# Two layers: gated causal attention, then bidirectional Mamba, each with routed experts

A Trainium2 kernel in raw Bass, and a series of changes to it. Each change is traced through the code, then its result is given.

The kernel is written with explicit engine programs and semaphores, one block per phase. PSUM is used as eight banks, and `Jobs` gives every PE job a bank and a place in that bank's order. PE adds to `bank_full` when a job is written, and its reader adds to `bank_done` when it is taken. The second layer runs `setup` once on the vector engine, with matching activations on the scalar engine, then `NT` chunks of the two scan directions, then a `last` loop over the batch. Further semaphores such as `setup_ready`, `pool1` and `ss_ready` order SBUF tensors between the engines and, for `pool1`, within Pool; the last two are waited for with counts computed from the loop index.

## The inputs

The reference program's inputs, by name, type and shape:

~~~text
L0_attn_x: float32 [2, 1024, 128]
L0_attn_w_qkv: float32 [128, 3072]
L0_attn_w_gate: float32 [128, 1024]
L0_attn_w_out: float32 [1024, 128]
L0_ffn_Wg: float32 [8, 128]
L0_ffn_bg: float32 [8]
L0_ffn_bias: float32 [8]
L0_ffn_W1: float32 [8, 512, 128]
L0_ffn_b1: float32 [8, 512]
L0_ffn_W2: float32 [8, 128, 512]
L0_ffn_b2: float32 [8, 128]
L0_ffn_Ws1: float32 [512, 128]
L0_ffn_bs1: float32 [512]
L0_ffn_Ws2: float32 [128, 512]
L0_ffn_bs2: float32 [128]
L1_attn_f_in_w: float32 [644, 128]
L1_attn_f_conv_w: float32 [384, 4]
L1_attn_f_conv_b: float32 [384]
L1_attn_f_dt_bias: float32 [4]
L1_attn_f_A_log: float32 [4]
L1_attn_f_Dp: float32 [4]
L1_attn_f_norm_w: float32 [256]
L1_attn_f_out_w: float32 [128, 256]
L1_attn_b_in_w: float32 [644, 128]
L1_attn_b_conv_w: float32 [384, 4]
L1_attn_b_conv_b: float32 [384]
L1_attn_b_dt_bias: float32 [4]
L1_attn_b_A_log: float32 [4]
L1_attn_b_Dp: float32 [4]
L1_attn_b_norm_w: float32 [256]
L1_attn_b_out_w: float32 [128, 256]
L1_ffn_W_router: float32 [128, 4]
L1_ffn_W1: float32 [4, 128, 512]
L1_ffn_b1: float32 [4, 512]
L1_ffn_Wo: float32 [512, 128]
L1_ffn_bo: float32 [128]
L1_ffn_ln_gamma: float32 [128]
L1_ffn_ln_beta: float32 [128]
~~~

## The kernel

This version passes the check below. Parts that the changes do not touch are left out, as marked.

~~~python
from contextlib import ExitStack
import concourse.bass as bass
from concourse import mybir
F32 = mybir.dt.float32
ALU = mybir.AluOpType
ACT = mybir.ActivationFunctionType
AX = mybir.AxisListType
P = 128
B, T, D = 2, 1024, 128
NT = T // P
GT = 4
GW = GT * P
NG = NT // GT
H, HD = 16, 64
NP = H // 2
E0, HT = 8, 4
HA = HD + 1
E1 = 4
MH, MN = 4, 64
DI = MH * 64
TAP = 4
CW = P + TAP - 1
NB = 8
HUGE = 2.0 ** 64
class Jobs:
# ... lines 26 to 30 left out
    def bank(self, name):
        return self.at[name] % NB
    def count(self, name, it, before=0):
        k = self.bank(name)
        return it * self.per[k] + (self.base[k] + self.at[name] // NB + 1 - before * self.per[k])
    def after(self, iterations):
        return [b + iterations * n for b, n in zip(self.base, self.per)]
def attention_jobs():
# ... lines 39 to 56 left out
def mamba_jobs():
# ... lines 58 to 66 left out
    names += [("yT", d) for d in range(2)]
    return names
def last_jobs():
    names = []
    for u in range(NG):
        names += [("ohT", u)] + [("mask", u, e) for e in range(E1)]
        names += [("sT", u)] + [("h", u, i) for i in range(HT)]
        names += [("s", u), ("ffn", u)]
    return names
def mean_and_variance(dve, stats, mean, part, var_eps, eps, then):
    even, odd = stats[:, :, 1], stats[:, :, 4]
    dve.tensor_tensor(part[:, 0, :], even, odd, ALU.subtract)
    dve.tensor_tensor(part[:, 1, :], stats[:, :, 2], stats[:, :, 5], ALU.add)
    then(dve.tensor_tensor(mean[:, :], even, odd, ALU.add))
    dve.tensor_tensor(part[:, 0, :], part[:, 0, :], part[:, 0, :], ALU.mult)
    dve.tensor_scalar(mean[:, :], mean[:, :], 0.5, None, ALU.mult)
    then(dve.tensor_scalar(part[:, 1, :], part[:, 1, :], 1.0 / D, eps, ALU.mult, ALU.add))
    return dve.scalar_tensor_tensor(out=var_eps[:, :], in0=part[:, 0, :], scalar=0.25, in1=part[:, 1, :],
                                    op0=ALU.mult, op1=ALU.add)
def build(nc, a, out):
    pairs_ready = NP * NG
    with ExitStack() as ctx:
        def sb(name, *shape, stack=ctx, dt=F32):
            return stack.enter_context(nc.sbuf_tensor(name, list(shape), dt))
        def sem(name):
            return ctx.enter_context(nc.semaphore(name))
        bank = [ctx.enter_context(nc.psum_tensor(f"bank{k}", [P, 512], F32)) for k in range(NB)]
        bank_full = [sem(f"bank_full{k}") for k in range(NB)]
# ... lines 95 to 100 left out
        dtr_all = sb("dtr_all", P, B, NT, MH)
        ident = sb("ident", P, P)
        flip = sb("flip", P, P)
        ident4 = sb("ident4", P, 4, P)
# ... lines 105 to 117 left out
        def awaiting(jobs):
            def await_full(eng, it, *name, before=0):
                eng.wait_ge(bank_full[jobs.bank(name)], jobs.count(name, it, before))
# ... lines 121 to 126 left out
            def psum(*name):
                return bank[jobs.bank(name)]
            def filled(ins, *name):
                ins.then_inc(bank_full[jobs.bank(name)], 1)
            def taken(ins, *name):
                ins.then_inc(bank_done[jobs.bank(name)], 1)
            return await_full, await_done, opened, psum, filled, taken
        with nc.Block() as block:
            @block.gpsimd
            def _(pool):
                pool.memset(ident[:, :], 0.0).then_inc(const_ready, 1)
                pool.memset(flip[:, :], 0.0).then_inc(const_ready, 1)
                pool.memset(causal[:, :], 1.0).then_inc(const_ready, 1)
# ... lines 140 to 157 left out
            def _(sp):
                for k in range(NB):
                    sp.sem_inc(bank_full[k], L0.per[k])
                    sp.sem_inc(bank_done[k], L0.per[k])
                for b in range(B):
                    for u in range(NG):
                        sp.dma_start(x_all[:, b, u * GT:(u + 1) * GT, :],
                                     a["x"][b, u * GW:(u + 1) * GW, :].rearrange("(k p) d -> p k d", p=P)
                                     ).then_inc(w_x, 16)
        with ExitStack() as l0:
            def s0(name, *shape):
                return sb(name, *shape, stack=l0)
            wqkv = s0("wqkv", P, 3 * H * HD)
            wgate = s0("wgate", P, H * HD)
            wout = s0("wout", P, NP, D)
            w1 = s0("w1", P, E0 + 1, 512)
            w2 = s0("w2", P, E0 + 1, HT, D)
            b1 = s0("b1", P, E0 + 1, HT)
            b2 = s0("b2", E0 + 1, D)
            wg = s0("wg", P, E0)
            bg_b = s0("bg_b", P, E0)
            bias_b = s0("bias_b", P, E0)
            xn_g = s0("xn_g", P, GT, D)
            xT_g = s0("xT_g", P, GW)
            stats = s0("stats", P, GT, 6)
            mean = s0("mean", P, GT)
            part = s0("part", P, 2, GT)
            vareps = s0("vareps", P, GT)
            rstd = s0("rstd", P, GT)
            logit = s0("logit", P, GT, E0)
            sexp = s0("sexp", P, GT, E0)
            score = s0("score", P, GT, E0)
            gt3 = s0("gt3", P, GT, E0, E0)
            eq3 = s0("eq3", P, GT, E0, E0)
            rank = s0("rank", P, GT, E0)
            w9 = s0("w9", P, GT, E0 + 1)
# ... lines 194 to 222 left out
            MW = 64
            with nc.Block() as block:
# ... lines 225 to 392 left out
                def _(act):
                    def layer(b):
                        for u in range(NG):
                            await_full(act, b, "xT", u)
                            taken(act.activation(xT_g[:, :], psum("xT", u)[:, :], ACT.Copy), "xT", u)
                            await_done(act, b, "router", u)
                            act.activation(sexp[:, :, :], logit[:, :, :], ACT.Exp, scale=-1.0).then_inc(sexp_ready, 1)
                            for j in range(2 * NP):
                                await_full(act, b, "qk", u, j)
# ... lines 402 to 444 left out
                            await_done(act, b, "ffn", u, E0)
                            act.activation(th[:, :, :], facc[:, :, :], ACT.Tanh, scale=0.5).then_inc(th_ready, 1)
                            act.wait_ge(pool_copied, b * NG + u)
                            await_full(act, b, "x2f", u)
# ... lines 449 to 454 left out
                def _(pool):
                    def layer(b):
                        for u in range(NG):
                            pool.wait_ge(var_ready, b * NG * 2 + (2 * u + 1))
                            pool.tensor_tensor(rstd[:, :], vareps[:, :], minus_half[:, 0:GT], ALU.pow
                                               ).then_inc(rstd_ready, 1)
                            for p in range(NP):
# ... lines 462 to 470 left out
                                pool.tensor_tensor(og_g[:, :, :], o_g[:, :, :], gate[:, :, p * P:(p + 1) * P],
                                                   ALU.mult).then_inc(og_ready, 1)
                            pool.wait_ge(var_ready, b * NG * 2 + (2 * u + 2))
                            pool.tensor_tensor(rstd[:, :], vareps[:, :], minus_half[:, 0:GT], ALU.pow
                                               ).then_inc(rstd_ready, 1)
                            pool.tensor_copy(x_all[:, b, u * GT:(u + 1) * GT, :], x1_g[:, :, :])
                            pool.wait_ge(xn_ready, b * NG * 2 + (2 * u + 2))
                            pool.tensor_copy(xn2_all[:, b, u * GT:(u + 1) * GT, :], xn2_g[:, :, :])
                            await_done(pool, b, "x2f", u)
                            c0 = TAP - 1 + u * GW
                            pool.tensor_copy(xTf_all[:, b, c0:c0 + GW], x2f_g[:, :])
                            await_done(pool, b, "x2r", u)
                            c0 = TAP - 1 + (NG - 1 - u) * GW
                            pool.tensor_copy(xTr_all[:, b, c0:c0 + GW], x2r_g[:, :]).then_inc(pool_copied, 1)
                    with pool.Fori(0, B) as b:
                        layer(b)
                STEPS = 1 + NG * (2 * 3 + 8 + 2 * NP + 4 * NP + 1)
                @block.vector
                def _(dve):
                    n = [0]
                    def layer(b):
                        def step(ins):
                            ins.then_inc(dve0, 1)
                            n[0] += 1
                            return n[0]
                        def after(count):
                            dve.wait_ge(dve0, b * STEPS + count)
                        def normalised(u, which, src, dst, half):
                            for k in range(GT):
                                m = dve.bn_stats(stats[:, k, :], src(k))
                            after(step(m))
                            mean_and_variance(dve, stats, mean, part, vareps, 1e-5, lambda m: after(step(m))
                                              ).then_inc(var_ready, 1)
                            dve.wait_ge(rstd_ready, b * NG * 2 + (2 * u + 1 + half))
                            for k in range(GT):
                                m = dve.tensor_scalar(dst[:, k, :], src(k), mean[:, k:k + 1], rstd[:, k:k + 1],
                                                      ALU.subtract, ALU.mult)
                            m.then_inc(xn_ready, 1)
                        kvc_zero = step(dve.memset(kvc[:, :, :, :], 0.0))
                        for u in range(NG):
                            normalised(u, "x", lambda k: x_all[:, b, u * GT + k, :], xn_g, 0)
                            await_full(dve, b, "router", u)
                            dve.wait_ge(w_router, 48)
                            lg = psum("router", u)[:, 0:GT * E0].rearrange("t (k e) -> t k e", k=GT)
                            s = step(dve.tensor_tensor(logit[:, :, :], lg, bg_b[:, :].unsqueeze(1).broadcast_to([P, GT, E0]), ALU.add))
                            after(s)
                            taken(dve.tensor_tensor(logit[:, :, :], logit[:, :, :],
                                                    bias_b[:, :].unsqueeze(1).broadcast_to([P, GT, E0]), ALU.add),
                                  "router", u)
                            dve.wait_ge(sexp_ready, b * NG + (u + 1))
                            after(step(dve.tensor_scalar(sexp[:, :, :], sexp[:, :, :], 1.0, None, ALU.add)))
                            after(step(dve.reciprocal(score[:, :, :], sexp[:, :, :])))
                            sj = score[:, :, :].unsqueeze(2).broadcast_to([P, GT, E0, E0])
                            se = score[:, :, :].unsqueeze(3).broadcast_to([P, GT, E0, E0])
                            s = step(dve.tensor_tensor(gt3[:, :, :, :], sj, se, ALU.is_gt))
                            after(step(dve.tensor_tensor(eq3[:, :, :, :], sj, se, ALU.is_equal)))
                            bf = before[:, :, :].rearrange("p e j -> p (e j)").unsqueeze(1).broadcast_to([P, GT, E0 * E0])
# ... lines 528 to 541 left out
                            def ffn_add(e):
# ... lines 543 to 552 left out
                                taken(m, "ffn", u, e)
                            def add_state(p, k, dst, src):
                                i, kk = k // 2, k % 2
                                for hh in range(2):
# ... lines 557 to 629 left out
        with ExitStack() as l1:
            def s1(name, *shape):
                return sb(name, *shape, stack=l1)
# ... lines 633 to 668 left out
            BT = s1("BT", MN, 2, B, P)
            CT = s1("CT", MN, 2, B, P)
# ... lines 671 to 681 left out
            S = s1("S", MN, 2, B, DI)
# ... lines 683 to 692 left out
            xm = s1("xm", P, E1, GW)
            h1T = s1("h1T", P, HT, GW)
            sT = s1("sT", P, GW)
            y_g = s1("y_g", P, GT, D)
            yh_g = s1("yh_g", P, GT, D)
            th1 = s1("th1", P, GT, D)
            sg1 = s1("sg1", P, GT, D)
            out_g = s1("out_g", P, NG, GT, D)
            stats1 = s1("stats1", P, GT, 6)
            mean1 = s1("mean1", P, GT)
            part1 = s1("part1", P, 2, GT)
            ve1 = s1("ve1", P, GT)
            rstd1 = s1("rstd1", P, GT)
            (w_mamba, w_small, w_last, u_ready, u_made, ln_ready, a_ready, dA_ready, dve1, dve2, dve3) = (sem(n) for n in (
                "mamba_w_loaded", "small_w_loaded", "last_w_loaded", "u_ready", "u_made", "ln_ready", "a_ready", "dA_ready",
                "dve1", "dve2", "dve3"))
            (alog_ready, expA_ready, setup_ready, chunk_ready, tap0_ready, conv_ready, bc_ready, xdt_ready, xE_ready, xD_ready,
             prow_ready, S2_ready, yt_ready, yg_ready, ss_ready, rs_ready, yn_ready, pool1) = (sem(n) for n in (
                "alog_ready", "expA_ready", "setup_ready", "chunk_ready", "tap0_ready", "conv_ready", "bc_ready", "xdt_ready", "xE_ready",
                "xD_ready", "prow_ready", "S2_ready", "yt_ready", "yg_ready", "ss_ready", "rs_ready", "yn_ready", "pool1"))
            (oh_ready, ve1_ready, rstd1_ready, g_ready, th1_ready, out_ready) = (sem(n) for n in (
                "oh_ready", "ve1_ready", "rstd1_ready", "g_ready", "th1_ready", "out_ready"))
            out_stored = [sem(f"out_stored{u}") for u in range(NG)]
            full1, done1, opened1, psum1, filled1, taken1 = awaiting(L1)
            full2, done2, opened2, psum2, filled2, taken2 = awaiting(L2)
            heads = lambda ap: ap.rearrange("p b (h i) -> p (b h) i", i=HD)
            per_head = lambda ap: ap.rearrange("p b h -> p (b h)").unsqueeze(2).broadcast_to([ap.shape[0], B * MH, HD])
            with nc.Block() as block:
                @block.sync
                def _(sp):
                    for dst, src in ((inw[:, :, :], "inw"), (convw[:, :, :, :], "convw"), (convb[:, :, :], "convb"),
                                     (zw[:, :, :], "zw"), (outw[:, :, :, :], "outw"), (normw[:, :, :], "normw")):
                        sp.dma_start(dst, a[src]).then_inc(w_mamba, 16)
                    for dst, src in ((dtb, "dt_bias"), (alog, "A_log"), (dskip, "Dp")):
                        sp.dma_start(dst[:, :, :], a[src].partition_broadcast(P)).then_inc(w_small, 16)
                    for dst, src in ((e1w1[:, :, :], "e1w1"), (e1b1[:, :], "e1b1"), (e1wo[:, :, :], "e1wo")):
                        sp.dma_start(dst, a[src]).then_inc(w_last, 16)
                    for dst, src in ((bo_b, "bo"), (gamma_b, "gamma"), (beta_b, "beta")):
                        sp.dma_start(dst[:, :], a[src].partition_broadcast(P)).then_inc(w_last, 16)
                    with sp.Fori(0, B) as b:
                        for u in range(NG):
                            sp.wait_ge(out_ready, b * NG + (u + 1))
                            sp.dma_start(out[bass.ds(b, 1), u * GW:(u + 1) * GW, :].rearrange("o (k p) d -> p (o k) d", p=P),
                                         out_g[:, u, :, :]).then_inc(out_stored[u], 16)
                    for u in range(NG):
                        sp.wait_ge(out_stored[u], 16 * B)
                @block.tensor
                def _(pe):
                    def chunk(c):
                        pe.wait_ge(chunk_ready, c + 1)
                        for d in range(2):
                            for b in range(B):
                                o = opened1(pe, c, "L", d, b)
                                for h in range(MH):
                                    m = pe.transpose(o[:, h * P:(h + 1) * P],
                                                     dAz_c[:, d, b, h:h + 1].broadcast_to([P, P]), ident[:, :])
                                filled1(m, "L", d, b)
                        for d in range(2):
                            for i in range(3):
                                o = opened1(pe, c, "conv", d, i)
                                filled1(pe.matmul(o[:, 0:B * CW], inw[:, d, i * P:(i + 1) * P],
                                                  xc[:, d, :, :].rearrange("p b t -> p (b t)"), start=True, stop=True),
                                        "conv", d, i)
                        for d in range(2):
                            o = opened1(pe, c, "z", d)
                            for b in range(B):
                                m = pe.matmul(o[:, b * DI:(b + 1) * DI], xc[:, d, b, TAP - 1:CW], zw[:, d, :],
                                              start=True, stop=True)
                            filled1(m, "z", d)
                        for d in range(2):
                            o = opened1(pe, c, "P", d)
                            pe.wait_ge(prow_ready, 2 * c + (d + 1))
                            for b in range(B):
                                for h in range(MH):
                                    pe.matmul(o[:, b * MH + h:b * MH + h + 1], Lm[0:1, d, b, h, :], dA_c[0:1, d, b, h:h + 1],
                                              start=True, stop=True)
                            filled1(pe.matmul(o[0:MN, 8:16], ones[0:1, 0:MN], prow[0:1, d, :, :].rearrange("p b h -> p (b h)"),
                                              start=True, stop=True), "P", d)
                        for d in range(2):
                            pe.wait_ge(bc_ready, 2 * c + (d + 1))
                            for b in range(B):
                                o = opened1(pe, c, "tr", d, b)
                                for i in range(2):
                                    pe.transpose(o[:, i * P:(i + 1) * P], xs[:, d, i, b, :], ident[:, :])
                                filled1(pe.transpose(o[:, DI:DI + MN], BT[:, d, b, :], ident[0:MN, 0:MN]), "tr", d, b)
                        for d in range(2):
                            o = opened1(pe, c, "G", d)
                            for b in range(B):
                                m = pe.matmul(o[:, b * P:(b + 1) * P], BT[:, d, b, :], CT[:, d, b, :],
                                              start=True, stop=True)
                            filled1(m, "G", d)
                        for d in range(2):
                            pe.wait_ge(xdt_ready, 2 * c + (d + 1))
                            done1(pe, c, "G", d)
                            if d == 0:
                                pe.wait_ge(setup_ready, 1)
                            done1(pe, c, "S", d, before=1)
                            for b in range(B):
# ... lines 791 to 811 left out
                    def last(b):
                        for u in range(NG):
                            pe.wait_ge(oh_ready, b * NG + (u + 1))
                            o = opened2(pe, b, "ohT", u)
                            for k in range(GT):
                                m = pe.transpose(o[0:E1, k * P:(k + 1) * P], oh_g[:, k, :], ident[:, :])
                            filled2(m, "ohT", u)
                            for e in range(E1):
                                o = opened2(pe, b, "mask", u, e)
                                for k in range(GT):
                                    m = pe.transpose(o[:, k * P:(k + 1) * P], oh_g[:, k, e:e + 1].broadcast_to([P, P]),
                                                     ident[:, :])
                                filled2(m, "mask", u, e)
                            o = opened2(pe, b, "sT", u)
                            for d in range(2):
                                for i in range(2):
                                    m = pe.matmul(o[:, :], outw[:, d, i, :],
                                                  yT_all[:, d, i, bass.ds(b, 1), u * GW:(u + 1) * GW].rearrange("p o t -> p (o t)"),
                                                  start=(d + i == 0), stop=(d + i == 2))
                            filled2(m, "sT", u)
                            done2(pe, b, "ohT", u)
                            for e in range(E1):
                                done2(pe, b, "mask", u, e)
                            pe.wait_ge(w_last, 96)
                            for i in range(HT):
                                o = opened2(pe, b, "h", u, i)
                                for e in range(E1):
                                    pe.matmul(o[:, :], e1w1[:, e, i * P:(i + 1) * P], xm[:, e, :], start=(e == 0), stop=False)
                                filled2(pe.matmul(o[:, :], e1b1[:, i * P:(i + 1) * P], ohT[:, :], start=False, stop=True),
                                        "h", u, i)
                            o = opened2(pe, b, "s", u)
                            done2(pe, b, "sT", u)
                            for k in range(GT):
                                m = pe.transpose(o[:, k * P:(k + 1) * P], sT[:, k * P:(k + 1) * P], ident[:, :])
                            filled2(m, "s", u)
                            o = opened2(pe, b, "ffn", u)
                            for i in range(HT):
                                done2(pe, b, "h", u, i)
                            for k in range(GT):
                                for i in range(HT):
                                    m = pe.matmul(o[:, k * P:(k + 1) * P], h1T[:, i, k * P:(k + 1) * P], e1wo[:, i, :],
                                                  start=(i == 0), stop=(i == HT - 1))
                            filled2(m, "ffn", u)
# ... lines 855 to 861 left out
                @block.scalar
                def _(act):
                    act.wait_ge(alog_ready, 1)
                    act.activation(expA[:, :, :], alog[:, :, :], ACT.Exp).then_inc(expA_ready, 1)
                    act.wait_ge(u_ready, 1)
                    act.activation(u_dt[:, :, :, :, :], u_dt[:, :, :, :, :], ACT.Exp).then_inc(u_made, 1)
                    act.wait_ge(ln_ready, 1)
                    act.activation(l_dt[:, :, :, :, :], w_dt[:, :, :, :, :], ACT.Ln).then_inc(u_made, 1)
                    act.wait_ge(a_ready, 1)
                    act.activation(dA_all[:, :, :, :, :], r_dt[:, :, :, :, :], ACT.Exp).then_inc(dA_ready, 1)
                    act.wait_ge(w_mamba, 96)
                    def chunk(c):
                        for d in range(2):
                            for i in range(3):
                                full1(act, c, "conv", d, i)
                                act.activation(cv[:, d, i, :, :], psum1("conv", d, i)[:, 0:B * CW].rearrange(
                                    "p (b t) -> p b t", b=B)[:, :, 0:P], ACT.Identity, bias=convb[:, d, i:i + 1],
                                    scale=convw[:, d, i, 0:1]).then_inc(tap0_ready, 1)
                        for d in range(2):
                            full1(act, c, "z", d)
                            act.wait_ge(yg_ready, 2 * c)
                            taken1(act.activation(zs[:, d, :, :].rearrange("p b i -> p (b i)"), psum1("z", d)[:, :], ACT.Silu),
                                   "z", d)
                        for d in range(2):
                            done1(act, c, "conv", d, 2)
                            done1(act, c, "conv", d, 1)
                            done1(act, c, "conv", d, 0)
                            act.activation(xs[:, d, :, :, :], cv[:, d, 0:2, :, :], ACT.Silu)
                            act.activation(BT[:, d, :, :], cv[0:MN, d, 2, :, :], ACT.Silu)
                            act.activation(CT[:, d, :, :], cv[MN:2 * MN, d, 2, :, :], ACT.Silu).then_inc(bc_ready, 1)
                        for d in range(2):
                            full1(act, c, "P", d)
                            act.activation(Pc[:, d, :, :].rearrange("p b h -> p (b h)"), psum1("P", d)[:, 0:8], ACT.Copy)
                            taken1(act.activation(Pend[:, d, :, :].rearrange("p b h -> p (b h)"), psum1("P", d)[0:MN, 8:16],
                                                  ACT.Copy), "P", d)
                        for d in range(2):
                            act.wait_ge(xD_ready, 2 * c)
                            for b in range(B):
                                full1(act, c, "tr", d, b)
                                act.activation(xtok[:, d, b, :], psum1("tr", d, b)[:, 0:DI], ACT.Copy)
                                taken1(act.activation(Btok[:, d, b, :], psum1("tr", d, b)[:, DI:DI + MN], ACT.Copy),
                                       "tr", d, b)
                        for d in range(2):
                            act.wait_ge(yg_ready, 2 * c + (d + 1))
                            for b in range(B):
                                m = act.activation(ysq[:, d, b, :], yg[:, d, b, :], ACT.Square, accum_out=ss[:, d, b:b + 1])
                            m.then_inc(ss_ready, 1)
                            act.wait_ge(rs_ready, 2 * c + (d + 1))
                            for b in range(B):
                                m = act.activation(yn[:, d, b, :], yg[:, d, b, :], ACT.Copy, scale=rs[:, d, b:b + 1])
                            m.then_inc(yn_ready, 1)
                        for d in range(2):
                            full1(act, c, "yT", d)
                            tile = c if d == 0 else (NT - 1) - c
                            dst = yT_all[:, d, :, :, :].rearrange("p i b (n t) -> p (i b) n t", t=P)[:, :, bass.ds(tile, 1), :]
                            taken1(act.activation(dst.rearrange("p q o t -> p q (o t)"),
                                                  psum1("yT", d)[:, :].rearrange("p (q t) -> p q t", q=4), ACT.Copy), "yT", d)
                    with act.Fori(0, NT) as c:
                        chunk(c)
                    def last(b):
                        for u in range(NG):
                            full2(act, b, "ohT", u)
                            taken2(act.activation(ohT[:, :], psum2("ohT", u)[0:E1, :], ACT.Copy), "ohT", u)
                            full2(act, b, "sT", u)
                            taken2(act.activation(sT[:, :], psum2("sT", u)[:, :], ACT.Copy), "sT", u)
                            for i in range(HT):
                                full2(act, b, "h", u, i)
                                taken2(act.activation(h1T[:, i, :], psum2("h", u, i)[:, :], ACT.Gelu), "h", u, i)
                            act.wait_ge(g_ready, b * NG + (u + 1))
                            act.activation(th1[:, :, :], yh_g[:, :, :], ACT.Tanh, scale=0.5).then_inc(th1_ready, 1)
                    with act.Fori(0, B) as b:
                        last(b)
                @block.gpsimd
                def _(pool):
                    pool.wait_ge(setup_ready, 1)
                    def chunk(c):
                        done1(pool, c, "P", 0, before=1)
                        done1(pool, c, "P", 1, before=1)
                        done1(pool, c, "z", 0, before=1)
                        done1(pool, c, "z", 1, before=1)
                        full1(pool, c, "L", 1, 1, before=1)
                        for d, src in enumerate((xTf_all, xTr_all)):
                            pool.tensor_copy(xc[:, d, :, :], src[:, :, bass.ds(c * P, CW)])
                        for dst, src in ((dt_c, dt_all), (dA_c, dA_all), (dAz_c, dAz_all)):
                            m = pool.tensor_copy(dst[:, :, :, :].rearrange("p d b h -> p (d b) h"),
                                                 src[:, :, :, bass.ds(c, 1), :].rearrange("p d b o h -> p (d b) (o h)"))
                        m.then_inc(chunk_ready, 1)
                        pool.wait_ge(chunk_ready, c + 1)
                        for d in range(2):
                            for b in range(B):
                                done1(pool, c, "tr", d, b)
                            full1(pool, c, "S", d, before=1)
                            pool.tensor_tensor(heads(xdt[:, d, :, :]), heads(xtok[:, d, :, :]), per_head(dt_c[:, d, :, :]),
                                               ALU.mult).then_inc(xdt_ready, 1)
                            pool.wait_ge(xdt_ready, 2 * c + (d + 1))
                            for b in range(B):
                                done1(pool, c, "L", d, b)
                            end = Lm[:, d, :, :, P - 1].rearrange("p b h -> p (b h)").unsqueeze(2).broadcast_to([P, B * MH, HD])
                            pool.tensor_tensor(heads(xE[:, d, :, :]), heads(xdt[:, d, :, :]), end, ALU.mult
                                               ).then_inc(xE_ready, 1)
                            pool.tensor_tensor(heads(xD[:, d, :, :]), heads(xtok[:, d, :, :]), per_head(dskip2[:, d, :, :]),
                                               ALU.mult).then_inc(xD_ready, 1)
                        for d in range(2):
                            done1(pool, c, "P", d)
                            full1(pool, c, "y", d, B - 1)
                            pool.tensor_tensor(heads(S2[:, d, :, :]), heads(S[:, d, :, :]), per_head(Pend[:, d, :, :]), ALU.mult
                                               ).then_inc(S2_ready, 1)
                            for b in range(B):
                                done1(pool, c, "y", d, b)
                            pool.wait_ge(xD_ready, 2 * c + 2)
                            pool.wait_ge(yn_ready, 2 * c + d)
                            pool.tensor_tensor(yg[:, d, :, :], yt[:, d, :, :], xD[:, d, :, :], ALU.add).then_inc(pool1, 1)
                            pool.wait_ge(pool1, 4 * c + (2 * d + 1))
                            done1(pool, c, "z", d)
                            pool.tensor_tensor(yg[:, d, :, :], yg[:, d, :, :], zs[:, d, :, :], ALU.mult).then_inc(yg_ready, 1)
                            pool.wait_ge(setup_ready, 1)
                            pool.wait_ge(ss_ready, 2 * c + (d + 1))
                            pool.tensor_scalar(ms[:, d, :], ss[:, d, :], 1.0 / DI, 1e-5, ALU.mult, ALU.add).then_inc(pool1, 1)
                            pool.wait_ge(pool1, 4 * c + (2 * d + 2))
                            pool.tensor_tensor(rs[:, d, :], ms[:, d, :], minus_half[:, 0:B], ALU.pow).then_inc(rs_ready, 1)
                    with pool.Fori(0, NT) as c:
                        chunk(c)
                    def last(b):
                        for u in range(NG):
                            full2(pool, b, "mask", 1 - u, E1 - 1, before=1 - u)
                            pool.tensor_copy(oh_g[:, :, :], oh_all[:, b, u * GT:(u + 1) * GT, :]).then_inc(oh_ready, 1)
                            pool.wait_ge(ve1_ready, b * NG + (u + 1))
                            pool.tensor_tensor(rstd1[:, :], ve1[:, :], minus_half[:, 0:GT], ALU.pow).then_inc(rstd1_ready, 1)
                    with pool.Fori(0, B) as b:
                        last(b)
                @block.vector
                def _(dve):
                    n = [0]
                    def step(ins, chain):
                        ins.then_inc(chain, 1)
                        n[0] += 1
                        return n[0]
                    def setup():
                        def then(ins):
                            dve.wait_ge(dve1, step(ins, dve1))
                        dve.memset(S[:, :, :, :], 0.0)
                        dve.wait_ge(w_small, 48)
                        dve.tensor_scalar(alog[:, :, :], alog[:, :, :], 88.7, None, ALU.min).then_inc(alog_ready, 1)
                        for d, src in enumerate((dtf_all[:, :, :, 0:MH], dtr_all[:, :, :, :])):
                            bias = dtb[:, d, :].unsqueeze(1).broadcast_to([P, B * NT, MH])
# ... lines 1007 to 1019 left out
                        then(dve.tensor_tensor(f(r_dt), f(r_dt), f(dt_all), ALU.mult))
                        dve.tensor_scalar(f(z_dt), f(z_dt), 0.0, None, ALU.max).then_inc(ln_ready, 1)
                        dve.wait_ge(ln_ready, 1)
                        then(dve.tensor_tensor(f(z_dt), f(z_dt), f(r_dt), ALU.subtract))
# ... lines 1024 to 1031 left out
                        then(m)
                        dve.tensor_scalar(f(r_dt), f(r_dt), 120.0 / HUGE, -HUGE, ALU.min, ALU.mult).then_inc(a_ready, 1)
                        lg = dtf_all[:, :, :, MH:2 * MH].rearrange("p b n e -> p (b n) e")
                        lj = lg.unsqueeze(2).broadcast_to([P, B * NT, E1, E1])
# ... lines 1036 to 1045 left out
                        for d in range(2):
                            for i in range(2):
                                dve.tensor_scalar(outw[:, d, i, :], outw[:, d, i, :], normw[:, d, i:i + 1], None, ALU.mult)
                        dve.wait_ge(dA_ready, 1)
                        then(dve.tensor_copy(f(dAz_all), f(dA_all)))
                        dve.memset(dAz_all[0:1, :, :, :, :], 0.0).then_inc(setup_ready, 1)
                    setup()
                    n[0] = 0
                    CHUNK_STEPS = 2 * 3 * 2 + 2 * 2
                    def chunk(c):
                        def after(count):
                            dve.wait_ge(dve2, c * CHUNK_STEPS + count)
                        for d in range(2):
# ... lines 1059 to 1091 left out
                        for d in range(2):
                            done1(dve, c, "P", d)
                            dve.wait_ge(pool1, 4 * c)
                            for b in range(B):
                                full1(dve, c, "y", d, b)
                                y = psum1("y", d, b)
                                after(step(dve.tensor_tensor(yt[:, d, b, :].rearrange("p (h i) -> p h i", i=HD),
                                                             y[:, DI:2 * DI].rearrange("p (h i) -> p h i", i=HD),
                                                             Pc[:, d, b, :].unsqueeze(2).broadcast_to([P, MH, HD]), ALU.mult), dve2))
                                taken1(dve.tensor_tensor(yt[:, d, b, :], y[:, 0:DI], yt[:, d, b, :], ALU.add), "y", d, b)
                            full1(dve, c, "S", d)
                            dve.wait_ge(S2_ready, 2 * c + (d + 1))
                            taken1(dve.tensor_tensor(S[:, d, :, :].rearrange("p b i -> p (b i)"), psum1("S", d)[0:MN, :],
                                                     S2[:, d, :, :].rearrange("p b i -> p (b i)"), ALU.add), "S", d)
                    with dve.Fori(0, NT) as c:
                        chunk(c)
                    assert n[0] == CHUNK_STEPS, n[0]
                    n[0] = 0
                    LAST_STEPS = NG * 7
                    def last(b):
                        def then(ins):
                            dve.wait_ge(dve3, b * LAST_STEPS + step(ins, dve3))
                        rows = lambda w: w[:, :].unsqueeze(1).broadcast_to([P, GT, D])
                        dve.wait_ge(w_last, 96)
                        for u in range(NG):
                            for e in range(E1):
                                full2(dve, b, "mask", u, e)
                                taken2(dve.tensor_tensor(xm[:, e, :], psum2("mask", u, e)[:, :],
                                                         xTf_all[:, b, TAP - 1 + u * GW:TAP - 1 + (u + 1) * GW], ALU.mult),
                                       "mask", u, e)
                            full2(dve, b, "ffn", u)
                            taken2(dve.tensor_tensor(y_g[:, :, :], psum2("ffn", u)[:, :].rearrange("t (k d) -> t k d", k=GT),
                                                     rows(bo_b), ALU.add), "ffn", u)
                            done2(dve, b, "ffn", u)
                            then(dve.tensor_tensor(y_g[:, :, :], y_g[:, :, :], xn2_all[:, b, u * GT:(u + 1) * GT, :], ALU.add))
                            for k in range(GT):
                                m = dve.bn_stats(stats1[:, k, :], y_g[:, k, :])
                            then(m)
                            mean_and_variance(dve, stats1, mean1, part1, ve1, 1e-12, then).then_inc(ve1_ready, 1)
                            dve.wait_ge(rstd1_ready, b * NG + (u + 1))
                            for k in range(GT):
                                m = dve.tensor_scalar(yh_g[:, k, :], y_g[:, k, :], mean1[:, k:k + 1], rstd1[:, k:k + 1],
                                                      ALU.subtract, ALU.mult)
                            then(m)
                            then(dve.tensor_tensor(yh_g[:, :, :], yh_g[:, :, :], rows(gamma_b), ALU.mult))
                            dve.tensor_tensor(yh_g[:, :, :], yh_g[:, :, :], rows(beta_b), ALU.add).then_inc(g_ready, 1)
                            dve.wait_ge(th1_ready, b * NG + (u + 1))
                            then(dve.scalar_tensor_tensor(out=sg1[:, :, :], in0=th1[:, :, :], scalar=1.0, in1=yh_g[:, :, :],
                                                          op0=ALU.add, op1=ALU.mult))
                            full2(dve, b, "s", u)
                            taken2(dve.tensor_tensor(sg1[:, :, :], psum2("s", u)[:, :].rearrange("t (k d) -> t k d", k=GT),
                                                     sg1[:, :, :], ALU.mult), "s", u)
                            done2(dve, b, "s", u)
                            dve.wait_ge(out_stored[u], 16 * b)
                            dve.scalar_tensor_tensor(out=out_g[:, u, :, :], in0=sg1[:, :, :], scalar=0.5,
                                                     in1=x_all[:, b, u * GT:(u + 1) * GT, :], op0=ALU.mult, op1=ALU.add
                                                     ).then_inc(out_ready, 1)
                    with dve.Fori(0, B) as b:
                        last(b)
                    assert n[0] == LAST_STEPS, n[0]
def layouts(i):
    import numpy as np
    c = np.ascontiguousarray
    both = lambda n: (i["L1_attn_f_" + n], i["L1_attn_b_" + n])
    xbc = slice(DI, 2 * DI + 2 * MN)
    iw = both("in_w")
    dt = slice(2 * DI + 2 * MN, None)
    return {
        "x": i["L0_attn_x"], "w_qkv": i["L0_attn_w_qkv"], "w_gate": i["L0_attn_w_gate"],
        "w_out": c(i["L0_attn_w_out"].reshape(NP, P, D).transpose(1, 0, 2)),
# ... lines 1162 to 1179 left out
def kernel(**inputs):
# ... lines 1181 to 1185 left out
    a = {n: nc.dram_tensor(f"in_{n}", v.shape, mybir.dt.from_np(v.dtype), kind="ExternalInput").ap()
         for n, v in arrays.items()}
    out = nc.dram_tensor("out_x", (B, T, D), F32, kind="ExternalOutput").ap()
# ... lines 1189 to 1192 left out
~~~

## The check

Each version is built for the chip and then run in the instruction-level simulator with its race detector on. The run must end, and the outputs must be finite and agree with the reference within bounds. A version can fail by a data race (a PSUM bank conflict among them), a semaphore race, a deadlock, NaN or inf, wrong values, a read of memory that it has not written, or a refusal by the build. The simulator fills memory that was never written with NaN and refuses most reads of bytes that still belong to an earlier tile.

## Change 1, to the kernel above

~~~diff
--- before.py
+++ after.py
@@ -760,6 +760,13 @@
                                               start=True, stop=True)
                             filled1(m, "z", d)
                         for d in range(2):
+                            for b in range(B):
+                                o = opened1(pe, c, "L", d, b)
+                                for h in range(MH):
+                                    m = pe.transpose(o[:, h * P:(h + 1) * P],
+                                                     dAz_c[:, d, b, h:h + 1].broadcast_to([P, P]), ident[:, :])
+                                filled1(m, "L", d, b)
+                        for d in range(2):
                             o = opened1(pe, c, "P", d)
                             pe.wait_ge(prow_ready, 2 * c + (d + 1))
                             for b in range(B):
@@ -868,7 +875,8 @@
                     act.wait_ge(ln_ready, 1)
                     act.activation(l_dt[:, :, :, :, :], w_dt[:, :, :, :, :], ACT.Ln).then_inc(u_made, 1)
                     act.wait_ge(a_ready, 1)
-                    act.activation(dA_all[:, :, :, :, :], r_dt[:, :, :, :, :], ACT.Exp).then_inc(dA_ready, 1)
+                    act.activation(dA_all[:, :, :, :, :], r_dt[:, :, :, :, :], ACT.Exp, scale=-HUGE
+                                   ).then_inc(dA_ready, 1)
                     act.wait_ge(w_mamba, 96)
                     def chunk(c):
                         for d in range(2):
~~~

The tensor engine now issues the "L" transposes a second time in each chunk, after the "z" matmuls, and the `ACT.Exp` that writes `dA_all` gains `scale=-HUGE`. Two things are to be checked: whether the increments of `bank_full` on the "L" banks match the counts that `L1` gives to their waiters, and whether `r_dt` times that scale is the intended exponent for `dA_all`.

`filled1(m, "L", d, b)` adds 1 to the `bank_full` of its bank. The job list is unedited, so `count` still allots each "L" name one fill per chunk, while the four names now give eight. That is a fault: on those banks the counter runs ahead, and a later wait is met before its own job is filled. PE gets there only after `chunk_ready`, which Pool posts after `setup_ready`, which DVE posts after `dve.wait_ge(dA_ready, 1)`. The `ACT.Exp` into `dA_all` therefore comes first.

DVE's write of `r_dt` that carries `a_ready` applies `ALU.min` with `120.0 / HUGE` and then `ALU.mult` with `-HUGE`, where `HUGE` is 2^64. `r_dt` thus already holds the finished negative exponent, no lower than -120. The Trainium skill's page "ScalarE: Activation LUTs" gives ACTIVATE as func(scale * in + bias), so the argument becomes 2^64 times |`r_dt`|. In fp32, exp overflows above about 88.7, which |`r_dt`| = 4.8e-18 already reaches. An exponent of -0.01 turns into +1.8e17, and `dA_all` receives inf.

Verdict: it produces NaN or inf.

Result: the version produced NaN or inf.

~~~text
NonfiniteError: dt.float32@r_dt_set:[[128, 128], [1, 128]]_acted has 16384 nonfinite elements, 100%
~~~

## Change 2, to the kernel above

~~~diff
--- before.py
+++ after.py
@@ -73,16 +73,6 @@
         names += [("sT", u)] + [("h", u, i) for i in range(HT)]
         names += [("s", u), ("ffn", u)]
     return names
-def mean_and_variance(dve, stats, mean, part, var_eps, eps, then):
-    even, odd = stats[:, :, 1], stats[:, :, 4]
-    dve.tensor_tensor(part[:, 0, :], even, odd, ALU.subtract)
-    dve.tensor_tensor(part[:, 1, :], stats[:, :, 2], stats[:, :, 5], ALU.add)
-    then(dve.tensor_tensor(mean[:, :], even, odd, ALU.add))
-    dve.tensor_tensor(part[:, 0, :], part[:, 0, :], part[:, 0, :], ALU.mult)
-    dve.tensor_scalar(mean[:, :], mean[:, :], 0.5, None, ALU.mult)
-    then(dve.tensor_scalar(part[:, 1, :], part[:, 1, :], 1.0 / D, eps, ALU.mult, ALU.add))
-    return dve.scalar_tensor_tensor(out=var_eps[:, :], in0=part[:, 0, :], scalar=0.25, in1=part[:, 1, :],
-                                    op0=ALU.mult, op1=ALU.add)
 def build(nc, a, out):
     pairs_ready = NP * NG
     with ExitStack() as ctx:
@@ -180,8 +170,7 @@
             xn_g = s0("xn_g", P, GT, D)
             xT_g = s0("xT_g", P, GW)
             stats = s0("stats", P, GT, 6)
-            mean = s0("mean", P, GT)
-            part = s0("part", P, 2, GT)
+            mv = s0("mv", P, GT, 2)
             vareps = s0("vareps", P, GT)
             rstd = s0("rstd", P, GT)
             logit = s0("logit", P, GT, E0)
@@ -484,7 +473,7 @@
                             pool.tensor_copy(xTr_all[:, b, c0:c0 + GW], x2r_g[:, :]).then_inc(pool_copied, 1)
                     with pool.Fori(0, B) as b:
                         layer(b)
-                STEPS = 1 + NG * (2 * 3 + 8 + 2 * NP + 4 * NP + 1)
+                STEPS = 1 + NG * (2 * (GT + 1) + 8 + 2 * NP + 4 * NP + 1)
                 @block.vector
                 def _(dve):
                     n = [0]
@@ -497,13 +486,15 @@
                             dve.wait_ge(dve0, b * STEPS + count)
                         def normalised(u, which, src, dst, half):
                             for k in range(GT):
-                                m = dve.bn_stats(stats[:, k, :], src(k))
+                                s = step(dve.bn_stats(stats[:, k, :], src(k)))
+                            after(s)
+                            for k in range(GT):
+                                m = dve.bn_aggr(mv[:, k, :], stats[:, k, :])
                             after(step(m))
-                            mean_and_variance(dve, stats, mean, part, vareps, 1e-5, lambda m: after(step(m))
-                                              ).then_inc(var_ready, 1)
+                            dve.tensor_scalar(vareps[:, :], mv[:, :, 1], 1e-5, None, ALU.add).then_inc(var_ready, 1)
                             dve.wait_ge(rstd_ready, b * NG * 2 + (2 * u + 1 + half))
                             for k in range(GT):
-                                m = dve.tensor_scalar(dst[:, k, :], src(k), mean[:, k:k + 1], rstd[:, k:k + 1],
+                                m = dve.tensor_scalar(dst[:, k, :], src(k), mv[:, k, 0:1], rstd[:, k:k + 1],
                                                       ALU.subtract, ALU.mult)
                             m.then_inc(xn_ready, 1)
                         kvc_zero = step(dve.memset(kvc[:, :, :, :], 0.0))
@@ -699,8 +690,7 @@
             sg1 = s1("sg1", P, GT, D)
             out_g = s1("out_g", P, NG, GT, D)
             stats1 = s1("stats1", P, GT, 6)
-            mean1 = s1("mean1", P, GT)
-            part1 = s1("part1", P, 2, GT)
+            mv1 = s1("mv1", P, GT, 2)
             ve1 = s1("ve1", P, GT)
             rstd1 = s1("rstd1", P, GT)
             (w_mamba, w_small, w_last, u_ready, u_made, ln_ready, a_ready, dA_ready, dve1, dve2, dve3) = (sem(n) for n in (
@@ -974,7 +964,6 @@
                             pool.wait_ge(pool1, 4 * c + (2 * d + 1))
                             done1(pool, c, "z", d)
                             pool.tensor_tensor(yg[:, d, :, :], yg[:, d, :, :], zs[:, d, :, :], ALU.mult).then_inc(yg_ready, 1)
-                            pool.wait_ge(setup_ready, 1)
                             pool.wait_ge(ss_ready, 2 * c + (d + 1))
                             pool.tensor_scalar(ms[:, d, :], ss[:, d, :], 1.0 / DI, 1e-5, ALU.mult, ALU.add).then_inc(pool1, 1)
                             pool.wait_ge(pool1, 4 * c + (2 * d + 2))
@@ -1107,7 +1096,7 @@
                         chunk(c)
                     assert n[0] == CHUNK_STEPS, n[0]
                     n[0] = 0
-                    LAST_STEPS = NG * 7
+                    LAST_STEPS = NG * 6
                     def last(b):
                         def then(ins):
                             dve.wait_ge(dve3, b * LAST_STEPS + step(ins, dve3))
@@ -1127,10 +1116,13 @@
                             for k in range(GT):
                                 m = dve.bn_stats(stats1[:, k, :], y_g[:, k, :])
                             then(m)
-                            mean_and_variance(dve, stats1, mean1, part1, ve1, 1e-12, then).then_inc(ve1_ready, 1)
+                            for k in range(GT):
+                                m = dve.bn_aggr(mv1[:, k, :], stats1[:, k, :])
+                            then(m)
+                            dve.tensor_scalar(ve1[:, :], mv1[:, :, 1], 1e-12, None, ALU.add).then_inc(ve1_ready, 1)
                             dve.wait_ge(rstd1_ready, b * NG + (u + 1))
                             for k in range(GT):
-                                m = dve.tensor_scalar(yh_g[:, k, :], y_g[:, k, :], mean1[:, k:k + 1], rstd1[:, k:k + 1],
+                                m = dve.tensor_scalar(yh_g[:, k, :], y_g[:, k, :], mv1[:, k, 0:1], rstd1[:, k:k + 1],
                                                       ALU.subtract, ALU.mult)
                             then(m)
                             then(dve.tensor_tensor(yh_g[:, :, :], yh_g[:, :, :], rows(gamma_b), ALU.mult))
@@ -1149,6 +1141,7 @@
                     with dve.Fori(0, B) as b:
                         last(b)
                     assert n[0] == LAST_STEPS, n[0]
+_SHAPES = {}
 def layouts(i):
     import numpy as np
     c = np.ascontiguousarray
~~~

Both layer norms now take mean and variance from `bn_aggr` into `mv` and `mv1` instead of from `mean_and_variance`, with new step totals, one Pool wait on `setup_ready` dropped and an empty `_SHAPES` added. Two things are to be checked: whether `STEPS` and `LAST_STEPS` equal the increments of `dve0` and `dve3` per iteration, and whether Pool's read of `minus_half` in `chunk` is ordered after its write.

`normalised` steps each of its `GT` = 4 `bn_stats` and then the last `bn_aggr`, which is 5 = `GT + 1`. Pool's two `pow` per `u` match two calls, so the term is 10 and `STEPS` is 1 + 2 * (10 + 8 + 16 + 32 + 1) = 135. In `last`, `then` is called for the `y_g` add, `bn_stats`, `bn_aggr`, the normalised `yh_g`, the `gamma_b` product and `sg1`: 6 per `u`, 12 in all, as `LAST_STEPS` says. Each wait on the last `bn_stats` or `bn_aggr` precedes the read of its result. The earlier ones come before it on DVE, so the same wait covers them. Column 0 of `mv` serves as mean, and column 1 plus eps goes to Pool.

Pool's program opens with `pool.wait_ge(setup_ready, 1)` before its `Fori`. `setup_ready` is raised with `then_inc` and `wait_ge` takes nothing off it, so the dropped wait could never block. The read of `minus_half` keeps the same ordering from the first wait.

Verdict: it passes the check.

Result: the version passed the check.

## Change 3, to the kernel above

~~~diff
--- before.py
+++ after.py
@@ -974,7 +974,6 @@
                             pool.wait_ge(pool1, 4 * c + (2 * d + 1))
                             done1(pool, c, "z", d)
                             pool.tensor_tensor(yg[:, d, :, :], yg[:, d, :, :], zs[:, d, :, :], ALU.mult).then_inc(yg_ready, 1)
-                            pool.wait_ge(setup_ready, 1)
                             pool.wait_ge(ss_ready, 2 * c + (d + 1))
                             pool.tensor_scalar(ms[:, d, :], ss[:, d, :], 1.0 / DI, 1e-5, ALU.mult, ALU.add).then_inc(pool1, 1)
                             pool.wait_ge(pool1, 4 * c + (2 * d + 2))
~~~

The change removes the `pool.wait_ge(setup_ready, 1)` that stood between the second write of `yg` and the wait on `ss_ready` in Pool's `chunk`. Two things are to be checked: whether all that Pool reads from `setup` in `chunk` is ordered after its writes by the remaining waits, and whether the `tensor_scalar` into `ms` starts only after the scalar engine has written `ss`.

In `chunk`, Pool reads `dt_all`, `dA_all`, `dAz_all`, `S`, `dskip2` and `minus_half`. Its program in this block begins with `pool.wait_ge(setup_ready, 1)`, ahead of `pool.Fori(0, NT)`. The increment sits on DVE's closing `dve.memset(dAz_all[0:1, :, :, :, :], 0.0)` in `setup`, after `dve.wait_ge(dA_ready, 1)`, so ACT's `dA_all` is covered too. The removed line asked for the same value of the same semaphore, and `wait_ge` subtracts nothing. It was already satisfied on each of its 16 passes, so the first wait carries the whole ordering.

ACT writes `ss[:, d, b:b + 1]` through `accum_out` for both `b`, and the second activation carries `ss_ready`, one increment per `d`. Pool still waits for `2 * c + (d + 1)` directly before the `tensor_scalar` into `ms`. ACT writes the same columns again only after `yg_ready` of the next chunk. Pool posts that after `pool.wait_ge(pool1, 4 * c + (2 * d + 2))`, so the read of `ss` is complete by then.

Verdict: it passes the check.

Result: the version passed the check.
